# A change to a kernel

A Trainium2 kernel in raw Bass. Each change is traced through the code before it is run; then its result is given, and at the end why.

## The kernel

This version passes the check below. Parts that the changes do not touch are left out, as marked.

~~~python
import math
from contextlib import ExitStack
import concourse.bass as bass
from concourse import mybir
F32 = mybir.dt.float32
F32R = mybir.dt.float32r
BF16 = mybir.dt.bfloat16
I32 = mybir.dt.int32
ALU = mybir.AluOpType
ACT = mybir.ActivationFunctionType
AX = mybir.AxisListType
P = 128
BATCH, SEQ, D = 4, 2048, 256
TILES = SEQ // P
CHUNK = 512
CHUNKS = SEQ // CHUNK
KC = D // P
EPS = 1e-5
HEADS, HD, FIELD = 16, 16, 512
LAST = FIELD - 2
EXPERTS, EHD = 16, 64
QKV = 3 * EHD
INNER, STATE, TAPS = 512, 16, 4
# ... lines 24 to 29 stand in the diff
    kpad = nc.dram_tensor("kernel_rows", (HEADS, 640), F32).ap()
    x2_dram = nc.dram_tensor("x_after_layer0", (BATCH, SEQ, D), F32).ap()
    x2T_dram = nc.dram_tensor("xT_after_layer0", (BATCH, D, SEQ), F32).ap()
    bc_dram = nc.dram_tensor("bc_rows", (2 * STATE, SEQ), F32).ap()
    top = ExitStack()
    with top:
        copies = {}
        def tile(stack, name, shape, dt=F32):
            copies[name] = copies.get(name, 0) + 1
            named = name if copies[name] == 1 else f"{name}_{copies[name]}"
            return stack.enter_context(nc.sbuf_tensor(named, shape, dt))
        sems = {}
        def sem(name):
            if name not in sems:
                sems[name] = nc.alloc_semaphore(name=name)
            return sems[name]
        def clear(names_before):
            numbers = [h.num for n, h in sems.items() if n not in names_before]
            nc.gpsimd.sem_clear(range(min(numbers), max(numbers) + 1))
# ... lines 49 to 52 left out
        PS = top.enter_context(nc.psum_tensor("PS", [P, 8 * CHUNK], F32))
        def bank(i, n=1):
            return PS[:, i * CHUNK:(i + n) * CHUNK]
# ... lines 56 to 58 left out
        half_pow = tile(top, "half_pow", [P, TILES])
        def layer_norm(name, s, tok, xT=None, tiles=TILES, tr_bank=6, times=1):
            stats = tile(s, name + "_stats", [P, tiles, 6])
# ... lines 62 to 66 left out
            tr_copied = sem(name + "_tr_copied")
            class Steps:
                done = norm_done
                copied = tr_copied
                @staticmethod
# ... lines 72 to 78 stand in the diff
                    dve.drain()
                    if times == 2:
                        dve.tensor_scalar(var[:, 4 * g:4 * g + 4], mv[:, 4 * g:4 * g + 4, 1], 1.0 + EPS, EPS * EPS,
                                          ALU.mult, ALU.add).then_inc(var_ready, 1)
                    else:
                        dve.tensor_scalar(var[:, 4 * g:4 * g + 4], mv[:, 4 * g:4 * g + 4, 1], EPS, None,
                                          ALU.add).then_inc(var_ready, 1)
                @staticmethod
                def root(pool, g):
                    pool.wait_ge(var_ready, g + 1)
                    w = slice(4 * g, 4 * g + 4)
                    pool.tensor_tensor(rstd[:, w], var[:, w], eps_pow[:, w], ALU.pow).then_inc(rstd_ready, 1)
                @staticmethod
                def scale(dve, g, to=None):
                    dve.wait_ge(rstd_ready, g + 1)
                    for i in range(4 * g, 4 * g + 4):
                        last = dve.tensor_scalar((tok if to is None else to)[:, i, :], tok[:, i, :], mv[:, i, 0:1], rstd[:, i:i + 1],
                                                 ALU.subtract, ALU.mult)
                    last.then_inc(norm_done, 1)
                @staticmethod
                def transpose(pe, g):
                    pe.wait_ge(norm_done, g + 1)
                    for p in (2 * g, 2 * g + 1):
                        if p >= 2:
                            pe.wait_ge(tr_copied, p - 1)
                        for k in range(KC):
                            for j in range(2):
                                o = bank(tr_bank + p % 2)[:, k * 256 + j * P:k * 256 + (j + 1) * P]
                                last = pe.transpose(o, tok[:, 2 * p + j, k * P:(k + 1) * P], ident[:, :])
                        last.then_inc(tr_ready, 1)
# ... lines 109 to 116 left out
        with nc.Block() as block:
            c0, c1 = sem("const_zeroed"), sem("const_ready")
            @block.gpsimd
            def _(pool):
                pool.memset(ident[:, :], 0.0)
                pool.memset(ones[:, :], 1.0)
                pool.memset(eps_pow[:, :], -0.5)
                pool.memset(half_pow[:, :], 0.5).then_inc(c0, 1)
                pool.wait_ge(c0, 1)
                pool.affine_select(out=ident[:, :], in_=ident[:, :], compare_op=ALU.not_equal, fill=1.0,
                                   base=0, pattern=[[-1, P]], channel_multiplier=1).then_inc(c1, 1)
        layer0(nc, t, out, top, tile, sem, sems, clear, release, bank, ident, ones, half_pow, layer_norm, kpad, x2_dram,
               x2T_dram)
        layer1(nc, t, out, top, tile, sem, sems, clear, bank, ident, ones, layer_norm, x2_dram, x2T_dram,
               bc_dram)
def layer0(nc, t, out, top, tile, sem, sems, clear, release, bank, ident, ones, half_pow, layer_norm, kpad, x2_dram,
           x2T_dram):
    with ExitStack() as L:
# ... lines 135 to 138 left out
        bq = tile(L, "bq", [P, 4 * KC])
        bg_half = tile(L, "bg_half", [P, KC])
        bout = tile(L, "bout", [P, D])
        toep = tile(L, "toep", [P, HEADS, FIELD])
        cct = tile(L, "cct", [P, KC, D])
        simn = tile(L, "simn", [P, KC, P])
# ... lines 145 to 147 left out
        xT = tile(L, "xT", [P, KC, SEQ])
        with ExitStack() as s:
            freq, damp, phase = (tile(s, n, [HEADS, 1]) for n in ("freq", "damp", "phase"))
            ti = tile(s, "ti", [HEADS, FIELD], I32)
            tf = tile(s, "tf", [HEADS, FIELD])
            ang = tile(s, "ang", [HEADS, FIELD])
            turns = tile(s, "turns", [HEADS, FIELD])
            decay = tile(s, "decay", [HEADS, FIELD])
            krow = tile(s, "krow", [HEADS, 640])
# ... lines 157 to 160 left out
            sim = tile(s, "sim", [P, KC, EXPERTS])
            simsq = tile(s, "simsq", [P, KC, EXPERTS])
            simr = tile(s, "simr", [P, EXPERTS])
            gts = tile(s, "gts", [P, EXPERTS])
            wmoh_in = tile(s, "wmoh_in", [P, KC, EXPERTS * QKV])
# ... lines 166 to 171 stand in the diff
            pw, m1, kst, tl = sem("setup_pow"), sem("setup_mm"), sem("kernel_stored"), sem("toep_loaded")
            with nc.Block() as block:
                @block.sync
                def _(sp):
                    for dst, name in ((freq, "wave_frequency"), (damp, "wave_damping"), (phase, "wave_phase")):
# ... lines 177 to 180 left out
                    with nc.allow_non_contiguous_dma(reason="a bias, once"):
                        sp.dma_start(bq[:, :], t["bqkvg"].rearrange("(m p) -> p m", p=P)).then_inc(small, 16)
# ... lines 183 to 185 left out
                    sp.dma_start(kpad, krow[:, :]).then_inc(kst, 16)
                    sp.dma_start(xT[:, :, :], t["xT"][0].rearrange("(k p) n -> p k n", p=P)).then_inc(big, 16)
                    sp.dma_start(bout[:, :], t["bout"].partition_broadcast(P)).then_inc(big, 16)
                    sp.dma_start(wout[:, :, :], t["WoutT"].rearrange("(k p) n -> p k n", p=P)).then_inc(big, 16)
                    sp.wait_ge(kst, 16)
                    sp.dma_start(toep[:, :, :], bass.AP(tensor=kpad.tensor, offset=0,
                                                        ap=[[1, P], [640, HEADS], [1, FIELD]])).then_inc(tl, 16)
                    sp.wait_ge(big, 16 * 4)
                @block.gpsimd
# ... lines 195 to 201 stand in the diff
                                       base=0, pattern=[[-1, P]], channel_multiplier=1).then_inc(c_mask, 1)
                    pool.wait_ge(v1, 7)
                    pool.tensor_tensor(simr[:, :], simr[:, :], half_pow[:, 0:EXPERTS], ALU.pow).then_inc(pw, 1)
                @block.scalar
                def _(act):
                    act.wait_ge(small, 16 * 7)
                    act.mul(bg_half[:, :], bq[:, 3 * KC:4 * KC], 0.5)
                    act.activation(gate_sig[:, :], gts[:, :], ACT.Tanh, scale=0.5)
                    act.activation(sm[:, 0:1], damp[:, :], ACT.Abs).then_inc(a1, 1)
                    act.wait_ge(a1, 1)
                    act.activation(sm[:, 1:2], sm[:, 0:1], ACT.Exp, scale=-1.0).then_inc(a1, 1)
                    act.wait_ge(a1, 2)
                    act.activation(sm[:, 2:3], sm[:, 1:2], ACT.Ln, bias=1.0).then_inc(a1, 1)
                    act.wait_ge(v1, 2)
                    act.activation(decay[:, :], tf[:, :], ACT.Exp, scale=sm[:, 3:4]).then_inc(a1, 1)
                    act.wait_ge(v1, 3)
                    act.activation(fc[:, :], fc[:, :], ACT.Exp, accum_out=sm[:, 6:7]).then_inc(a1, 1)
# ... lines 219 to 226 left out
                def _(dve):
# ... lines 228 to 234 left out
                    dve.tensor_scalar(sm[:, 3:4], sm[:, 3:4], -1.0, None, ALU.mult).then_inc(v1, 1)
# ... lines 236 to 287 left out
                    for k in range(KC):
                        dve.tensor_tensor(simn[:, k, 0:EXPERTS], sim[:, k, :], simr[:, :], ALU.mult)
                    dve.wait_ge(m1, 2)
                    for k in range(KC):
                        dve.tensor_tensor(cct[:, k, :].rearrange("p (i d) -> p i d", d=HD),
                                          bank(1 + k)[:, 0:HEADS].unsqueeze(2).broadcast_to([P, HEADS, HD]),
                                          dm[:, :].unsqueeze(1).broadcast_to([P, HEADS, HD]), ALU.mult)
# ... lines 295 to 300 left out
                def _(pe):
                    pe.wait_ge(sq_ready, 1)
                    for k in range(KC):
                        last = pe.matmul(bank(0)[:, 0:EXPERTS], ones[:, :], simsq[:, k, :],
                                         start=(k == 0), stop=(k == KC - 1))
                    last.then_inc(m1, 1)
                    fr = fcx[:, :, :].rearrange("i j d -> i (j d)")
                    for k in range(KC):
                        last = pe.matmul(bank(1 + k)[:, 0:HEADS], fr[:, k * P:(k + 1) * P],
                                         ident[0:HEADS, 0:HEADS], start=True, stop=True)
                    last.then_inc(m1, 1)
        outside = set(sems)
        tok = tile(L, "tok", [P, TILES, D])
        ss, rs = tile(L, "ss", [P, TILES]), tile(L, "rs", [P, TILES])
# ... lines 315 to 414 stand in the diff
                    for k in range(KC):
# ... lines 416 to 427 stand in the diff
                    for j in range(4):
                        h = c * 8 + 2 * j + e
                        last = pe.matmul(bank(4 + c)[32 * j:32 * j + 32, sc * P:FIELD], dpad[:, sc, h, :],
                                         toep[:, h, 0:FIELD - sc * P], start=(q == 0), stop=(q == len(steps) - 1),
                                         tile_position=(0, 32 * j))
                last.then_inc(cv, 1)
            pe.wait_ge(cvc, KC)
            for m in range(KC):
                for k in range(KC):
                    last = pe.matmul(bank(6 + m), cct[:, k, m * P:(m + 1) * P], conv[:, k, :],
                                     start=(k == 0), stop=(k == KC - 1))
                last.then_inc(fcr, 1)
            for i in range(TILES):
                pe.wait_ge(wd, i // 4 + 1)
                if i >= 5:
                    pe.wait_ge(su, i - 4)
                for k in range(KC):
                    last = pe.matmul(bank(i % 5)[:, 0:D],
                                     qg[:, k, i * P:(i + 1) * P], wout[:, k, :], start=(k == 0), stop=(k == KC - 1))
                last.then_inc(mm, 1)
                if i in (10, 14):
                    ln1.transpose(pe, (i - 10) // 4)
            logits(0)
            logits(1)
            ln1.transpose(pe, 2)
# ... lines 453 to 458 stand in the diff
            for g in range(TILES // 4):
                act.wait_ge(ln1.done, g + 1)
                for i in range(4 * g, 4 * g + 4):
                    if i >= 2:
                        act.wait_ge(sr, i - 1)
# ... lines 464 to 489 stand in the diff
                dve.tensor_tensor(qg[:, m, 0:LAST + 1], qg[:, m, 0:LAST + 1], bank(6 + m)[:, 0:LAST + 1], ALU.mult)
            dve.drain()
            for n in range(CHUNKS):
                at = slice(max(LAST + 1, n * CHUNK), (n + 1) * CHUNK)
# ... lines 494 to 499 stand in the diff
                    dve.tensor_tensor(tok[:, i, :], tok[:, i, :], bank(i % 5)[:, 0:D], ALU.add).then_inc(su, 1)
                ln1.statistics(dve, g)
                if g:
# ... lines 503 to 509 stand in the diff
    q_parts = tile(heads, "q_parts", [P, SEQ], F32R)
    k_hi2 = tile(heads, "k_hi2", [P, SEQ], F32R)
    k_lo = tile(heads, "k_lo", [P, SEQ], F32R)
    v = tile(heads, "v", [P, TILES, P])
    with ExitStack() as g:
# ... lines 515 to 517 left out
        sp_, lr, lt, le, lx = (sem(n) for n in ("norm_root", "logits_mm", "logits_taken", "logits", "logits_exp"))
# ... lines 519 to 532 left out
        with nc.Block() as block:
            @block.gpsimd
            def _(pool):
                pool.memset(v[:, :, EHD:P], 0.0)
                for i in range(TILES):
                    pool.wait_ge(hi, i + 1)
                    if i >= 2:
                        pool.wait_ge(pr, SLABS * (i - 1))
                    pool.tensor_tensor(xlo[:, i % 2, :, :], xT[:, :, i * P:(i + 1) * P],
                                       xhi[:, i % 2, :, :].bitcast(F32), ALU.subtract).then_inc(lo, 1)
                    if i == 1:
                        pool.memset(k_lo[:, :].bitcast(F32), 0.0).then_inc(kz, 1)
            @block.tensor
            def _(pe):
# ... lines 547 to 554 left out
                def logits(g):
                    for i in range(4 * g, 4 * g + 4):
                        at = (i - TILES // 2) * EXPERTS
# ... lines 558 to 560 left out
                    last.then_inc(lr, 1)
# ... lines 562 to 585 left out
            def _(dve):
                def low_parts(i):
                    at = slice(i * P, (i + 1) * P)
# ... lines 589 to 701 left out
    with ExitStack() as g:
# ... lines 703 to 706 left out
        scale = 1.0 / math.sqrt(EHD)
        sr, mr, pr, tr, tc, tc_first, pv, ou = (sem(n) for n in (
# ... lines 709 to 712 left out
        first = {i: min(n for n, x in enumerate(chunks) if x[0] == i) for i in range(TILES)}
        first[TILES] = len(chunks)
        with nc.Block() as block:
            @block.sync
            def _(sp):
                sp.dma_start(xT[:, :, :], t["xT"][(b + 1) % BATCH].rearrange("(k p) n -> p k n", p=P))\
                  .then_inc(sem("next_xT"), 16)
                sp.wait_ge(sem("next_xT"), 16)
# ... lines 721 to 727 left out
            def _(pe):
                def scores(i):
                    tile_q = slice(i * P, (i + 1) * P)
                    for n in range(first[i], first[i + 1]):
# ... lines 732 to 734 left out
                        at = slice(c * CHUNK, c * CHUNK + keys)
# ... lines 736 to 742 left out
                        last.then_inc(sr, 1)
# ... lines 744 to 754 left out
                for i in range(TILES):
                    if i + 1 < TILES:
                        scores(i + 1)
                    for n in range(first[i], first[i + 1]):
# ... lines 759 to 766 left out
                        last.then_inc(tr, 1)
# ... lines 768 to 771 left out
            def _(dve):
                def maximum(i):
                    for n in range(first[i], first[i + 1]):
                        _, c, keys = chunks[n]
                        dve.wait_ge(sr, n + 1)
# ... lines 777 to 783 left out
                    dve.tensor_scalar(mneg[:, i:i + 1], top, -scale, None, ALU.mult).then_inc(mr, 1)
# ... lines 785 to 794 left out
                for i in range(TILES):
# ... lines 796 to 799 left out
                    for n in range(first[i] + 1, first[i + 1]):
                        keys = chunks[n][2]
                        dve.wait_ge(tr, n + 1)
# ... lines 803 to 807 left out
            def _(act):
                for i in range(TILES):
                    act.wait_ge(mr, i + 1)
                    for n in range(first[i], first[i + 1]):
                        _, c, keys = chunks[n]
                        act.activation(prob[:, i % 2, c * CHUNK:c * CHUNK + keys], bank(c)[:, 0:keys], ACT.Exp,
                                       bias=mneg[:, i:i + 1], scale=scale, accum_out=den[:, i, c:c + 1])\
                           .then_inc(pr, 1)
                    n, keys = first[i], chunks[first[i]][2]
                    act.wait_ge(tr, n + 1)
                    if n >= 2:
                        act.wait_ge(pv, n - 1)
                    act.activation(probT[:, n % 2, 0:keys], bank(4 + n % 2)[:, 0:keys], ACT.Copy).then_inc(tc_first, 1)
    heads.close()
    with ExitStack() as g:
# ... lines 823 to 830 stand in the diff
            @block.sync
            def _(sp):
                for g in range(TILES // 4):
# ... lines 834 to 844 stand in the diff
                    if i >= 2:
                        pool.wait_ge(tr, 2 * i - 2)
                    pool.tensor_tensor(mix[:, i % 2, :, :],
                                       attn[:, i, :].unsqueeze(1).broadcast_to([P, EXPERTS, EHD]),
                                       rw[:, i, :].unsqueeze(2).broadcast_to([P, EXPERTS, EHD]), ALU.mult)\
                        .then_inc(mr, 1)
                    if i >= 6 and i % 4 == 2:
                        ln2.root(pool, (i - 6) // 4)
                ln2.root(pool, TILES // 4 - 1)
            @block.tensor
            def _(pe):
                def project(i):
                    pe.wait_ge(tc, 2 * i + 2)
                    if i >= 2:
                        pe.wait_ge(yu, i - 1)
                    for q, (x, part, k) in enumerate(passes):
                        last = pe.matmul(bank(4 + i % 2)[:, 0:D], x[:, i % 2, k, :], wo[part][:, k, :],
                                         start=(q == 0), stop=(q == len(passes) - 1))
                    last.then_inc(yr, 1)
                for i in range(TILES):
                    pe.wait_ge(mr, i + 1)
# ... lines 866 to 868 left out
                    for h in range(2):
                        for k in range(4 * h, 4 * h + 4):
                            last = pe.transpose(bank(2 * (i % 2) + h)[:, (k % 4) * P:(k % 4 + 1) * P],
                                                flat[:, k * P:(k + 1) * P], ident[:, :])
                        last.then_inc(tr, 1)
                    if i:
# ... lines 875 to 882 stand in the diff
                def add(i):
                    dve.wait_ge(yr, i + 1)
                    dve.tensor_tensor(tok[:, i, :], tok[:, i, :], bank(4 + i % 2)[:, 0:D], ALU.add).then_inc(yu, 1)
                def low_parts(i):
                    for h in range(2):
                        dve.wait_ge(th, 2 * i + h + 1)
                        if i >= 2:
                            dve.wait_ge(yr, i - 1)
# ... lines 891 to 894 left out
                for i in range(TILES):
                    low_parts(i)
                    if i:
                        add(i - 1)
                    if i and i % 4 == 0:
# ... lines 900 to 908 stand in the diff
                for i in range(TILES):
                    for h in range(2):
                        act.wait_ge(tr, 2 * i + h + 1)
                        if i >= 2:
                            act.wait_ge(yr, i - 1)
                        act.activation(mix_hi[:, i % 2, 4 * h:4 * h + 4, :],
                                       bank(2 * (i % 2) + h).rearrange("p (k n) -> p k n", k=4),
                                       ACT.Copy).then_inc(th, 1)
                    if i >= 9 and i % 4 == 1:
                        ln2.copy(act, (i - 9) // 4)
                ln2.copy(act, 2)
                ln2.copy(act, 3)
def layer1(nc, t, out, top, tile, sem, sems, clear, bank, ident, ones, layer_norm, x2_dram, x2T_dram, bc_dram):
    with ExitStack() as L:
        kept = tile(L, "kept", [P, MOE_TOK // P, D])
        with ExitStack() as W:
# ... lines 925 to 932 left out
            tok = tile(W, "tok1", [P, TILES, D])
            xT = tile(W, "x2T", [P, KC, SEQ])
            w_x_in, w_out, turned0 = shared[:, 0:2, :], shared[:, 2:4, :].rearrange("p a (c d) -> p (a c) d", d=D), shared
            first = First(sem)
            with ExitStack() as s:
# ... lines 938 to 950 left out
                def project(g, xT_ready, xT_parts, before=None, first=None):
                    return projection(nc, tile, sem, bank, ident, xT, w_x_in, w_dt, w_x, cw, cb, bdt, a_neg, bc_dram, u, dt,
                                      dtu, b_cols, turned0, tok, da, h, hc, c_sb, halo, bc, late_rows, xT_ready, xT_parts, before, first)
                def scan(g):
                    return selective_scan(nc, sem, bank, ident, tok, u, dt, dtu, b_cols, turned0, skip, a_neg, bc_dram,
                                          kept, da, h, hc, c_sb, state, late_rows)
                def finish(g, b, ahead, scanned):
                    return output(nc, b, ahead, g, tile, sem, bank, ident, tok, xT, w_z, w_x_in, w_out, t["W_in"], t["W_out"],
                                  dt, dtu, turned0, x2_dram, x2T_dram, kept, layer_norm, out, scanned)
                with ExitStack() as g:
                    J = project(g, first.xT, 1, None, first)
                    with nc.Block() as block:
                        @block.sync
                        def _(sp):
                            sp.dma_start(w_x_in[:, :, :], t["W_in"][:, 0:INNER].rearrange("(k p) n -> p k n", p=P))\
                              .then_inc(first.w_in, 16)
                            for half in range(2):
                                at = slice(half * HALF, (half + 1) * HALF)
                                sp.dma_start(xT[:, :, at], x2T_dram[BATCH - 1].rearrange("(k p) n -> p k n", p=P)[:, :, at])\
                                  .then_inc(first.xT[half], 16)
# ... lines 971 to 973 left out
                            with nc.allow_non_contiguous_dma(reason="a vector, once"):
                                sp.dma_start(dskip[:, :], t["D"].rearrange("(m p) -> p m", p=P)).then_inc(first.skip, 16)
# ... lines 976 to 979 left out
                        def _(pool):
                            J.gpsimd(pool)
                        @block.tensor
                        def _(pe):
                            J.tensor(pe)
                        @block.scalar
                        def _(act):
                            with nc.allow_non_contiguous_dma(reason="vectors, once"):
                                act.dma_start(cw[:, :, :], t["conv_w"].rearrange("(m p) j -> p m j", p=P))\
                                   .then_inc(first.conv, 16)
                                act.dma_start(cb[:, :], t["conv_b"].rearrange("(m p) -> p m", p=P)).then_inc(first.conv, 16)
                                act.dma_start(bdt[:, :], t["b_dt"].rearrange("(m p) -> p m", p=P)).then_inc(first.bias, 16)
                            act.dma_start(a_neg[:, :], t["A_log"].partition_broadcast(P)).then_inc(first.a_log, 16)
                            J.scalar(act)
                        @block.vector
                        def _(dve):
                            J.vector(dve)
                            dve.wait_ge(first.skip, 16)
                            for m in range(KI):
                                dve.tensor_scalar(skip[:, m, :], ident[:, :], dskip[:, m:m + 1], None, ALU.mult)
                clear(outside)
                with nc.Fori(0, BATCH - 1) as it:
                    with ExitStack() as g:
                        S = scan(g)
# ... lines 1004 to 1007 left out
                            def _(sp):
                                S.sync(sp)
                                O.sync(sp)
                                J.sync(sp)
                                J.stored(sp)
                            @block.gpsimd
                            def _(pool):
                                S.gpsimd(pool)
                                J.gpsimd(pool)
                                O.gpsimd(pool)
                            @block.tensor
                            def _(pe):
                                S.tensor(pe, O)
                                O.tensor(pe)
                                J.tensor(pe)
                            @block.scalar
                            def _(act):
                                S.scalar(act, O)
                                O.scalar(act)
                                J.scalar(act)
                            @block.vector
                            def _(dve):
                                S.vector(dve)
                                O.vector(dve)
                                J.vector(dve)
                    clear(outside)
                with ExitStack() as g:
                    S = scan(g)
# ... lines 1036 to 1038 left out
                        def _(sp):
                            S.sync(sp)
                            O.sync(sp)
                            O.stored(sp)
                        @block.gpsimd
                        def _(pool):
                            S.gpsimd(pool)
                            O.gpsimd(pool)
                        @block.tensor
                        def _(pe):
                            S.tensor(pe, O)
                            O.tensor(pe)
                        @block.scalar
                        def _(act):
                            S.scalar(act, O)
                            O.scalar(act)
                        @block.vector
                        def _(dve):
                            S.vector(dve)
                            O.vector(dve)
                            O.last_scale(dve)
# ... lines 1060 to 1064 left out
        self.conv, self.bias, self.a_log, self.skip = (sem(n) for n in ("taps_first", "b_dt_first", "a_log_first", "d_first"))
        self.a_exp, self.a_neg = sem("a_exp"), sem("a_neg")
        self.xT = [sem(f"first_x2T{half}") for half in range(2)]
def turned_at(turned0, dtu, q):
    return turned0[:, :, :] if q == 0 else dtu[:, :, (q - 1) * CHUNK:q * CHUNK]
def projection(nc, tile, sem, bank, ident, xT, w_x_in, w_dt, w_x, cw, cb, bdt, a_neg, bc_dram, u, dt, dtu, b_cols,
# ... lines 1071 to 1076 left out
    pr, cp, cv, uu, z = (sem(n) for n in (
# ... lines 1078 to 1082 left out
    units = [(half, m) for half in range(2) for m in range(KI)]
    U, AHEAD = 2 * KI, KI + 2
    bc_bank, dt_bank = [0, 2], [2, 0, 2, 0, 2, 0, 2, 0]
    class Steps:
# ... lines 1087 to 1099 left out
        def stored(sp):
# ... lines 1101 to 1109 left out
        def tensor(pe):
# ... lines 1111 to 1131 left out
            def bc_proj(half):
# ... lines 1133 to 1139 left out
                for k in range(KI):
                    for j in range(2):
                        n, rows = 2 * half + j, slice(2 * STATE * j, 2 * STATE * (j + 1))
# ... lines 1143 to 1278 left out
        def vector(dve):
            def conv(v):
# ... lines 1281 to 1293 left out
            def softplus(v):
                half, m = units[v]
                at = slice(half * HALF, (half + 1) * HALF)
# ... lines 1297 to 1324 left out
def selective_scan(nc, sem, bank, ident, tok, u, dt, dtu, b_cols, turned0, skip, a_neg, bc_dram, kept, da, h, hc, c_sb,
# ... lines 1326 to 1328 left out
    QUARTERS, N = CHUNKS, STATE
# ... lines 1330 to 1332 left out
    S = len(steps)
# ... lines 1334 to 1340 left out
    xt, xd, pd, br, dr, sd, sv, hr, yr, yd = (sem(n) for n in (
# ... lines 1342 to 1348 left out
    class Steps:
        all_scanned, y_kept, b_turned = (sd, KI * S), (yd, 4 * QUARTERS), (br, KI * (S - 1))
        y_kept_half, products = (yd, 4 * QUARTERS - 2), (hr, 2 * S)
        @staticmethod
        def tensor(pe, after):
            def place(x):
                kind, i, j = fills[number[x] - 4]
# ... lines 1356 to 1359 left out
            def turn(q, c):
                x = ("turn", q, c)
                place(x)
                for m in range(KI):
                    at = q * CHUNK + c * P
# ... lines 1365 to 1376 left out
            def fill(x):
                kind, i, j = x
# ... lines 1379 to 1382 left out
            def gather(s_, j):
# ... lines 1384 to 1393 left out
                if j == 1:
                    c, m = n // 4, n % 4
                    at = q * CHUNK + c * P
# ... lines 1397 to 1422 left out
        def scalar(act, after):
# ... lines 1424 to 1427 left out
            def times_b(s_, c):
# ... lines 1429 to 1434 left out
                act.activation(bt_at[s_ % 2][:, c, :], turned(q)[:, c, :], ACT.Copy,
                               scale=b_cols[:, 4 * q + c, n:n + 1]).then_inc(pd, 1)
# ... lines 1437 to 1495 left out
def output(nc, b, ahead, g, tile, sem, bank, ident, tok, xT, w_z, w_x_in, w_out, w_in_dram, w_out_dram, dt, dtu, turned0,
# ... lines 1497 to 1499 left out
    th = dtu[:, :, (CHUNKS - 1) * CHUNK:CHUNKS * CHUNK].rearrange("p (w j) n -> p w j n", w=2)
    xT_in = [sem(f"next_x2T{half}") for half in range(2)]
    pr, tr, yt, zu, mm, su, st = (sem(n) for n in ("z_proj", "z_silu", "y_turned", "z_used", "out_mm",
# ... lines 1503 to 1509 left out
    units = [(n, h) for n in range(CHUNKS) for h in range(KI // 2)]
    class Steps:
# ... lines 1512 to 1514 left out
        products = scanned.products
# ... lines 1516 to 1576 left out
        def vector(dve):
            def gate(u):
                n, h = units[u]
                at = slice(n * CHUNK, (n + 1) * CHUNK)
# ... lines 1581 to 1607 left out
        def sync(sp):
# ... lines 1609 to 1615 left out
            if ahead is not None:
                sp.dma_start(w_x_in, w_in_dram[:, 0:INNER].rearrange("(k p) n -> p k n", p=P)).then_inc(w_in_in, 16)
                for n in range(CHUNKS):
                    at = slice(n * CHUNK, (n + 1) * CHUNK)
# ... lines 1620 to 1627 left out
        def stored(sp):
            sp.wait_ge(st, 16 * TILES // 4)
    return Steps
def experts(nc, t, out, s, tile, sem, bank, ident, ones, tok, layer_norm):
    MT = MOE_TOK // P
    GU = 2 * MOE_F
    st = sem("moe_out_stored")
# ... lines 1635 to 1650 left out
    th = tile(s, "moe_th", [P, 2, KC, MOE_TOK])
    inter = tile(s, "inter", [P, 2, KC, MOE_TOK])
    inter_hi, inter_lo = (tile(s, "inter_" + part, [P, 3, KC, MOE_TOK], F32R) for part in ("hi", "lo"))
    ld, tr, xh, xl = sem("moe_loaded"), sem("x3_tr"), sem("x3_hi"), sem("x3_lo")
# ... lines 1655 to 1877 left out
~~~

## The check

Each version is built for the chip and then run in the instruction-level simulator with its race detector on. The run must end, and the outputs must be finite and agree with the reference within bounds. A version can fail by a data race, a semaphore race, a deadlock, NaN or inf, wrong values, a read of memory that it has not written, or a refusal by the build. The simulator fills memory that was never written with NaN and refuses most reads of bytes that still belong to an earlier tile.

## Change 1, to the kernel above

~~~diff
--- before.py
+++ after.py
@@ -24,6 +24,7 @@
 KI = INNER // P
 MOE_E, MOE_TOK, MOE_F = 8, 512, 256
 LIMIT, ALPHA = 7.0, 1.702
+STORES = 2 * 16 * TILES // 4
 MASKED = -1e30
 HALF = SEQ // 2
 def build_program(nc, t, out):
@@ -72,7 +73,13 @@
                 def statistics(dve, g):
                     dve.drain()
                     for i in range(4 * g, 4 * g + 4):
-                        dve.bn_stats(stats[:, i, :], tok[:, i, :])
+                        Steps.sums(dve, i)
+                    Steps.spread(dve, g)
+                @staticmethod
+                def sums(dve, i):
+                    dve.bn_stats(stats[:, i, :], tok[:, i, :])
+                @staticmethod
+                def spread(dve, g):
                     dve.drain()
                     for i in range(4 * g, 4 * g + 4):
                         dve.bn_aggr(mv[:, i, :], stats[:, i, :])
@@ -166,6 +173,7 @@
             wo_in = tile(s, "wo_in", [P, EXPERTS * EHD // P, D])
             hi_ready = sem("wmoh_hi_ready")
             small, big, c_zero, c_mask = sem("small_loaded"), sem("big_loaded"), sem("pads_zero"), sem("mask_ready")
+            stored = sem("x2_stored")
             moh_in, wo_loaded = sem("wmoh_loaded"), sem("wo_loaded")
             iota_ready, a1, v1 = sem("iota_ready"), sem("setup_act"), sem("setup_dve")
             sq_ready = sem("squares_ready")
@@ -195,7 +203,7 @@
                 def _(pool):
                     pool.iota(ti[:, :], pattern=[[1, FIELD]], base=0, channel_multiplier=0).then_inc(iota_ready, 1)
                     pool.memset(simn[:, :, EXPERTS:P], 0.0)
-                    pool.memset(krow[:, :], 0.0)
+                    pool.memset(krow[:, :], 0.0).then_inc(stored, STORES)
                     pool.memset(causal[:, :], 0.0).then_inc(c_zero, 1)
                     pool.wait_ge(c_zero, 1)
                     pool.affine_select(out=causal[:, :], in_=causal[:, :], compare_op=ALU.is_ge, fill=MASKED,
@@ -315,100 +323,77 @@
         with nc.Fori(0, BATCH) as b:
             with ExitStack() as s:
                 wave_branch(nc, t, b, s, tile, sem, bank, ident, tok, xT, wqkvg, bq, bg_half, bout, wout, toep,
-                            cct, layer_norm, simn, half_pow, ss, rs, tl)
+                            cct, layer_norm, simn, half_pow, ss, rs, tl, stored)
+            nc.gpsimd.sem_clear(stored)
             with ExitStack() as s:
                 head_mixture(nc, t, b, s, tile, sem, bank, ident, half_pow, tok, xT, wmoh, wo, simn, gate_sig, causal,
                              ident_bf, ss, rs,
-                             layer_norm, x2_dram, x2T_dram)
+                             layer_norm, x2_dram, x2T_dram, stored)
             clear(outside)
+        with nc.Block() as block:
+            @block.sync
+            def _(sp):
+                sp.wait_ge(stored, STORES)
         release(outside)
 def wave_branch(nc, t, b, s, tile, sem, bank, ident, tok, xT, wqkvg, bq, bg_half, bout, wout, toep, cct,
-                layer_norm, simn, half_pow, ss, rs, toep_loaded):
+                layer_norm, simn, half_pow, ss, rs, toep_loaded, stored):
     qg = tile(s, "qg", [P, KC, SEQ])
     dep = tile(s, "dep", [P, KC, FIELD])
     tail = tile(s, "tail", [P, KC, CHUNKS])
     dpad = tile(s, "dpad", [P, 4, HEADS, 32])
     conv = tile(s, "conv", [P, KC, FIELD])
     lastg = tile(s, "lastg", [P, KC])
-    first = s.enter_context(ExitStack())
-    dep_late = tile(first, "dep_late", [P, 2, CHUNK])
-    tmp = tile(first, "feat_tmp", [P, 2, 5, CHUNK])
-    qf = tile(first, "qf", [P, 2, CHUNK])
-    proj, feat, used = sem("proj_ready"), sem("feat_ready"), sem("proj_used")
+    dep_late = tile(s, "dep_late", [P, 2, CHUNK])
+    tmp = tile(s, "feat_tmp", [P, 2, 5, CHUNK])
+    qf = tile(s, "qf", [P, 2, CHUNK])
+    sq = tile(s, "sq", [P, 2, D])
+    ln1 = layer_norm("ln1", s, tok, xT)
+    kvp, qgp, kf, qgf = sem("kv_proj"), sem("qg_proj"), sem("k_feat"), sem("qg_feat")
+    vu, qu, rv, dz, tb = sem("v_used"), sem("q_used"), sem("cells_reversed"), sem("pads_cleared"), sem("tok_biased")
+    tr, trc, cv, cvc, fcr = (sem(n) for n in ("dep_tr", "dep_copied", "conv_ready", "conv_copied", "field_ready"))
+    wd, mm, su = sem("wave_done"), sem("wout_ready"), sem("wout_used")
+    sr, sp_, lr = (sem(n) for n in ("norm_sums", "norm_root", "logits_mm"))
     units = [(c, n) for c in range(KC) for n in range(CHUNKS)]
     with nc.Block() as block:
         @block.sync
         def _(sp):
+            sp.wait_ge(stored, STORES)
             sp.dma_start(tok[:, :, :], t["x"][b].rearrange("(i p) d -> p i d", p=P)).then_inc(sem("tok_in"), 16)
             sp.wait_ge(sem("tok_in"), 16)
         @block.gpsimd
         def _(pool):
-            pool.memset(dpad[:, :, :, :], 0.0)
+            pool.wait_ge(stored, STORES)
+            pool.memset(dpad[:, :, :, :], 0.0).then_inc(dz, 1)
             pool.wait_ge(sem("tok_in"), 16)
             pool.tensor_tensor(tok[:, :, :], tok[:, :, :], bout[:, :].unsqueeze(1).broadcast_to([P, TILES, D]),
-                               ALU.add)
+                               ALU.add).then_inc(tb, 1)
+            def norm(g):
+                w = slice(4 * g, 4 * g + 4)
+                pool.wait_ge(sr, 4 * g + 4)
+                pool.tensor_tensor(rs[:, w], ss[:, w], half_pow[:, w], ALU.pow).then_inc(sp_, 1)
+            for g in range(TILES // 4):
+                ln1.root(pool, g)
+                if g >= 2:
+                    norm(g - 2)
+            norm(TILES // 4 - 2)
+            norm(TILES // 4 - 1)
         @block.tensor
         def _(pe):
-            for u, (c, n) in enumerate(units):
-                if u >= 2:
-                    pe.wait_ge(used, u - 1)
-                for kind in range(4):
+            def products(u, kinds, ready):
+                c, n = units[u]
+                for kind in kinds:
                     m = kind * KC + c
                     for k in range(KC):
                         last = pe.matmul(bank(4 * (u % 2) + kind), wqkvg[:, k, m * P:(m + 1) * P],
                                          xT[:, k, n * CHUNK:(n + 1) * CHUNK], start=(k == 0), stop=(k == KC - 1))
-                last.then_inc(proj, 1)
-        @block.scalar
-        def _(act):
-            for u, (c, n) in enumerate(units):
-                act.wait_ge(proj, u + 1)
+                last.then_inc(ready, 1)
+            for u in range(len(units)):
                 if u >= 2:
-                    act.wait_ge(used, u - 1)
-                w = u % 2
-                q, k, g = bank(4 * w), bank(4 * w + 1), bank(4 * w + 3)
-                act.activation(tmp[:, w, 0, :], q, ACT.Exp, bias=bq[:, c:c + 1])
-                act.activation(tmp[:, w, 1, :], q, ACT.Relu, bias=bq[:, c:c + 1])
-                act.activation(tmp[:, w, 2, :], k, ACT.Exp, bias=bq[:, KC + c:KC + c + 1])
-                act.activation(tmp[:, w, 3, :], k, ACT.Relu, bias=bq[:, KC + c:KC + c + 1])
-                act.activation(tmp[:, w, 4, :], g, ACT.Tanh, bias=bg_half[:, c:c + 1], scale=0.5)\
-                   .then_inc(feat, 1)
-        @block.vector
-        def _(dve):
-            def reverse(c, sc):
-                cells = dep[:, c, sc * P:(sc + 1) * P]
-                dve.tensor_copy(conv[:, c, sc * P:(sc + 1) * P],
-                                bass.AP(tensor=cells.tensor, offset=cells.offset + P - 1,
-                                        ap=[list(cells.ap[0]), [-1, P]]))
-            for u, (c, n) in enumerate(units):
-                w, at = u % 2, slice(n * CHUNK, (n + 1) * CHUNK)
-                dve.wait_ge(feat, u + 1)
-                dve.drain()
-                dve.scalar_tensor_tensor(qf[:, 0, :], tmp[:, w, 0, :], 1.0, tmp[:, w, 1, :], ALU.min, ALU.add)
-                dve.scalar_tensor_tensor(qf[:, 1, :], tmp[:, w, 2, :], 1.0, tmp[:, w, 3, :], ALU.min, ALU.add)
-                dve.drain()
-                dve.scalar_tensor_tensor(qg[:, c, at], tmp[:, w, 4, :], 1.0, qf[:, 0, :], ALU.add, ALU.mult)
-                deposit = dep[:, c, :] if n == 0 else dep_late[:, w, :]
-                dve.scalar_tensor_tensor(deposit, bank(4 * w + 2), bq[:, 2 * KC + c:2 * KC + c + 1],
-                                         qf[:, 1, :], ALU.add, ALU.mult).then_inc(used, 1)
-                dve.drain()
-                dve.tensor_reduce(tail[:, c, n:n + 1], deposit[:, LAST if n == 0 else 0:CHUNK], AX.X, ALU.add)
-                if n == 0:
-                    for sc in range(FIELD // P - 1):
-                        reverse(c, sc)
-                if n == CHUNKS - 1:
-                    dve.drain()
-                    dve.tensor_reduce(dep[:, c, LAST:LAST + 1], tail[:, c, :], AX.X, ALU.add)
-                    dve.drain()
-                    reverse(c, FIELD // P - 1)
-    tr, trc, cv, cvc, fcr = (sem(n) for n in ("dep_tr", "dep_copied", "conv_ready", "conv_copied", "field_ready"))
-    wd, mm, su = sem("wave_done"), sem("wout_ready"), sem("wout_used")
-    sr, sp_, lr = (sem(n) for n in ("norm_sums", "norm_root", "logits_mm"))
-    first.close()
-    sq = tile(s, "sq", [P, 2, D])
-    ln1 = layer_norm("ln1", s, tok, xT)
-    with nc.Block() as block:
-        @block.tensor
-        def _(pe):
+                    pe.wait_ge(vu, u - 1)
+                products(u, (1, 2), kvp)
+                if u >= 2:
+                    pe.wait_ge(qgf, u - 1)
+                products(u, (0, 3), qgp)
             def logits(g):
                 pe.wait_ge(ln1.copied, 2 * g + 2)
                 for i in range(4 * g, 4 * g + 4):
@@ -416,12 +401,20 @@
                         last = pe.matmul(bank(5)[:, i * EXPERTS:(i + 1) * EXPERTS], xT[:, k, i * P:(i + 1) * P],
                                          simn[:, k, 0:EXPERTS], start=(k == 0), stop=(k == KC - 1))
                 last.then_inc(lr, 1)
+            pe.wait_ge(vu, 7)
+            pe.wait_ge(qgf, 7)
             for sc in range(4):
+                if sc == 0:
+                    pe.wait_ge(rv, 7)
+                elif sc == 3:
+                    pe.wait_ge(rv, 8)
                 for c in range(KC):
                     last = pe.transpose(bank(sc)[:, c * P:(c + 1) * P], conv[:, c, sc * P:(sc + 1) * P], ident[:, :])
                 last.then_inc(tr, 1)
             pe.wait_ge(trc, 4)
             pe.wait_ge(toep_loaded, 16)
+            pe.wait_ge(vu, 8)
+            pe.wait_ge(qgf, 8)
             for c in range(KC):
                 steps = [(0, 0)] + [(e, sc) for sc in range(1, 4) for e in range(2)] + [(1, 0)]
                 for q, (e, sc) in enumerate(steps):
@@ -453,6 +446,23 @@
             ln1.transpose(pe, 3)
         @block.scalar
         def _(act):
+            for u, (c, n) in enumerate(units):
+                w = u % 2
+                q, k, g = bank(4 * w), bank(4 * w + 1), bank(4 * w + 3)
+                act.wait_ge(kvp, u + 1)
+                if u == 0:
+                    act.wait_ge(stored, STORES)
+                if u >= 2:
+                    act.wait_ge(vu, u - 1)
+                act.activation(tmp[:, w, 2, :], k, ACT.Exp, bias=bq[:, KC + c:KC + c + 1])
+                act.activation(tmp[:, w, 3, :], k, ACT.Relu, bias=bq[:, KC + c:KC + c + 1]).then_inc(kf, 1)
+                act.wait_ge(qgp, u + 1)
+                if u >= 2:
+                    act.wait_ge(qu, u - 1)
+                act.activation(tmp[:, w, 0, :], q, ACT.Exp, bias=bq[:, c:c + 1])
+                act.activation(tmp[:, w, 1, :], q, ACT.Relu, bias=bq[:, c:c + 1])
+                act.activation(tmp[:, w, 4, :], g, ACT.Tanh, bias=bg_half[:, c:c + 1], scale=0.5)\
+                   .then_inc(qgf, 1)
             for c in range(KC):
                 act.wait_ge(cv, c + 1)
                 act.activation(conv[:, c, :], bank(4 + c), ACT.Copy).then_inc(cvc, 1)
@@ -464,26 +474,57 @@
                     act.activation(sq[:, i % 2, :], tok[:, i, :], ACT.Square, accum_out=ss[:, i:i + 1])\
                        .then_inc(sr, 1)
                 ln1.copy(act, g)
-        @block.gpsimd
-        def _(pool):
-            def norm(g):
-                w = slice(4 * g, 4 * g + 4)
-                pool.wait_ge(sr, 4 * g + 4)
-                pool.tensor_tensor(rs[:, w], ss[:, w], half_pow[:, w], ALU.pow).then_inc(sp_, 1)
-            for g in range(TILES // 4):
-                ln1.root(pool, g)
-                if g >= 2:
-                    norm(g - 2)
-            norm(TILES // 4 - 2)
-            norm(TILES // 4 - 1)
         @block.vector
         def _(dve):
+            def reverse(c, sc):
+                cells = dep[:, c, sc * P:(sc + 1) * P]
+                return dve.tensor_copy(conv[:, c, sc * P:(sc + 1) * P],
+                                       bass.AP(tensor=cells.tensor, offset=cells.offset + P - 1,
+                                               ap=[list(cells.ap[0]), [-1, P]]))
+            def deposit_unit(u):
+                c, n = units[u]
+                w = u % 2
+                dve.wait_ge(kf, u + 1)
+                if u == 0:
+                    dve.wait_ge(stored, STORES)
+                dve.drain()
+                dve.scalar_tensor_tensor(qf[:, 1, :], tmp[:, w, 2, :], 1.0, tmp[:, w, 3, :], ALU.min, ALU.add)
+                dve.drain()
+                deposit = dep[:, c, :] if n == 0 else dep_late[:, w, :]
+                dve.scalar_tensor_tensor(deposit, bank(4 * w + 2), bq[:, 2 * KC + c:2 * KC + c + 1],
+                                         qf[:, 1, :], ALU.add, ALU.mult).then_inc(vu, 1)
+                dve.drain()
+                dve.tensor_reduce(tail[:, c, n:n + 1], deposit[:, LAST if n == 0 else 0:CHUNK], AX.X, ALU.add)
+                if n == 0:
+                    for sc in range(FIELD // P - 1):
+                        reverse(c, sc).then_inc(rv, 1)
+                if n == CHUNKS - 1:
+                    dve.drain()
+                    dve.tensor_reduce(dep[:, c, LAST:LAST + 1], tail[:, c, :], AX.X, ALU.add)
+                    dve.drain()
+                    reverse(c, FIELD // P - 1).then_inc(rv, 1)
+            def gate_unit(u):
+                c, n = units[u]
+                w, at = u % 2, slice(n * CHUNK, (n + 1) * CHUNK)
+                dve.wait_ge(qgf, u + 1)
+                dve.scalar_tensor_tensor(qf[:, 0, :], tmp[:, w, 0, :], 1.0, tmp[:, w, 1, :], ALU.min, ALU.add)
+                dve.drain()
+                dve.scalar_tensor_tensor(qg[:, c, at], tmp[:, w, 4, :], 1.0, qf[:, 0, :], ALU.add, ALU.mult)\
+                   .then_inc(qu, 1)
+            U = len(units)
+            for u in range(U):
+                deposit_unit(u)
+                if u < U - 1:
+                    gate_unit(u)
+            dve.wait_ge(dz, 1)
             for sc in range(4):
                 dve.wait_ge(tr, sc + 1)
                 src = bank(sc)[:, 0:D].rearrange("p (j e d) -> p j e d", e=2, d=HD)
                 dst = dpad[:, sc, :, :].rearrange("p (j e) c -> p j e c", e=2)
                 dve.tensor_copy(dst[:, :, 0, 0:HD], src[:, :, 0, :])
                 dve.tensor_copy(dst[:, :, 1, HD:2 * HD], src[:, :, 1, :]).then_inc(trc, 1)
+            gate_unit(U - 1)
+            dve.drain()
             for m in range(KC):
                 dve.wait_ge(fcr, m + 1)
                 dve.tensor_copy(lastg[:, m:m + 1], bank(6 + m)[:, LAST:LAST + 1])
@@ -494,6 +535,7 @@
                 for m in range(KC):
                     op = dve.tensor_scalar(qg[:, m, at], qg[:, m, at], lastg[:, m:m + 1], None, ALU.mult)
                 op.then_inc(wd, 1)
+            dve.wait_ge(tb, 1)
             for g in range(TILES // 4):
                 for i in range(4 * g, 4 * g + 4):
                     dve.wait_ge(mm, i + 1)
@@ -503,7 +545,7 @@
                     ln1.scale(dve, g - 1)
             ln1.scale(dve, TILES // 4 - 1)
 def head_mixture(nc, t, b, s, tile, sem, bank, ident, half_pow, tok, xT, wmoh, wo, simn, gate_sig, causal, ident_bf,
-                 ss, rs, layer_norm, x2_dram, x2T_dram):
+                 ss, rs, layer_norm, x2_dram, x2T_dram, stored):
     rw = tile(s, "rw", [P, TILES, EXPERTS])
     attn = tile(s, "attn", [P, TILES, EHD])
     heads = s.enter_context(ExitStack())
@@ -823,8 +865,8 @@
         x2T = tile(g, "x2T_out", [P, KC, SEQ])
         mix = tile(g, "mix", [P, 2, EXPERTS, EHD])
         mix_hi, mix_lo = (tile(g, n, [P, 2, 8, P], F32R) for n in ("mix_hi", "mix_lo"))
-        mr, tr, th, tc, yr, yu, st = (sem(n) for n in (
-            "mix_ready", "mix_tr", "mix_hi_ready", "mix_lo_ready", "o_ready", "o_used", "x2_stored"))
+        mr, tr, th, tc, yr, yu = (sem(n) for n in (
+            "mix_ready", "mix_tr", "mix_hi_ready", "mix_lo_ready", "o_ready", "o_used"))
         passes = [(x, part, k) for k in range(8) for x, part in ((mix_hi, 0), (mix_hi, 1), (mix_lo, 0))]
         ln2 = layer_norm("ln2", g, tok, x2T)
         with nc.Block() as block:
@@ -834,11 +876,10 @@
                     rows = slice(4 * g * P, 4 * (g + 1) * P)
                     sp.wait_ge(ln2.done, g + 1)
                     sp.dma_start(x2_dram[b][rows, :].rearrange("(i p) d -> p i d", p=P),
-                                 tok[:, 4 * g:4 * g + 4, :]).then_inc(st, 16)
+                                 tok[:, 4 * g:4 * g + 4, :]).then_inc(stored, 16)
                     sp.wait_ge(ln2.copied, 2 * g + 2)
                     sp.dma_start(x2T_dram[b].rearrange("(k p) n -> p k n", p=P)[:, :, rows],
-                                 x2T[:, :, rows]).then_inc(st, 16)
-                sp.wait_ge(st, 2 * 16 * TILES // 4)
+                                 x2T[:, :, rows]).then_inc(stored, 16)
             @block.gpsimd
             def _(pool):
                 for i in range(TILES):
@@ -875,8 +916,8 @@
                         project(i - 1)
                     if i >= 9 and i % 4 == 1:
                         ln2.transpose(pe, (i - 9) // 4)
+                ln2.transpose(pe, 2)
                 project(TILES - 1)
-                ln2.transpose(pe, 2)
                 ln2.transpose(pe, 3)
             @block.vector
             def _(dve):
@@ -900,9 +941,15 @@
                         ln2.statistics(dve, i // 4 - 1)
                         if i > 4:
                             ln2.scale(dve, i // 4 - 2)
+                    if i == TILES - 2:
+                        ln2.scale(dve, TILES // 4 - 2)
+                    if i == TILES - 1:
+                        for n in range(TILES - 4, TILES - 1):
+                            ln2.sums(dve, n)
                 add(TILES - 1)
-                ln2.statistics(dve, TILES // 4 - 1)
-                ln2.scale(dve, TILES // 4 - 2)
+                dve.drain()
+                ln2.sums(dve, TILES - 1)
+                ln2.spread(dve, TILES // 4 - 1)
                 ln2.scale(dve, TILES // 4 - 1)
             @block.scalar
             def _(act):
~~~

### Trace

1. The diff, in order.
 - A constant `STORES = 2 * 16 * TILES // 4`.
 - `statistics` splits into `sums` (bn_stats for one tile) and `spread` (drain, bn_aggr, var). The leading drain stays in `statistics`.
 - A setup semaphore `stored` ("x2_stored"); the `krow` memset raises it by STORES.
 - The batch loop clears `stored` between the two branches, and a final block waits for it.
 - `wave_branch` merges two blocks into one. The temporaries now live as long as `sq` and `ln1`. New semaphores: kvp, qgp, kf, qgf, vu, qu, rv, dz, tb.
 - `head_mixture` counts its stores on `stored` and drops its own final wait.
 - Its tensor queue moves `ln2.transpose(pe, 2)` ahead of `project(15)`.
 - Its vector queue scales group 2 at i = 14, takes sums of tiles 12 to 14 at i = 15, then adds tile 15 and finishes.

2. `stored` values. STORES = 2*16*16//4 = 128. Each batch issues 4 groups x 2 DMAs x 16 = 128. The first batch finds 128 from the memset, which completes before the setup block ends. The clear on gpsimd follows the wave block, where SP, Pool, ACT and DVE have all waited. The next increments come in the last block of `head_mixture`, with other blocks between. At 128 every one of the eight DMAs has landed; the Trainium skill's DMA page says that only the full count means so. The name is in `outside`, so `clear(outside)` leaves it alone. The count closes. Whether `sem_clear` takes a bare handle, and whether an increment of 128 is encodable, does not show in the printed lines.

3. Do stores still in flight meet writes of the next batch? They read `tok` and `x2T_out`. SP waits before loading `tok`, and Pool waits before `dpad`. ACT waits at u = 0 before `tmp`, and DVE waits at u = 0 before `qf`, `dep` and `conv`. PE writes only PSUM. After the last batch a block waits for 128 before layer 1 reads the DRAM copies. This closes.

4. Projection banks. Unit u uses banks 4w to 4w+3 with w = u % 2. At u = 2, `pe.wait_ge(vu, 1)` means that deposit 0 has read bank 2, and that deposit waited `kf` 1, so ACT has read bank 1. `pe.wait_ge(qgf, 1)` covers banks 0 and 3. At u = 7 the values are 6 and 6, which cover unit 5. For the transposes into banks 0 to 3, `vu` 7 and `qgf` 7 cover unit 6. For the convolution in banks 4 and 5, and the `cct` matmuls in banks 6 and 7, both at 8 cover unit 7. No bank conflict.

5. `tmp` reuse. ACT at u waits `vu` u-1 for slots 2 and 3, and `qu` u-1 for slots 0, 1 and 4. `deposit_unit` drains between reading `tmp` and the op that raises `vu`. `gate_unit` does the same between `qf[:, 0]` and `qu`. Between successive gates there is a `deposit_unit` with drains, including between gate 6 and gate 7. After gate 7 a drain precedes the read of `qg`. This closes.

6. `rv` counts. u = 0 gives 3, u = 3 gives 4, u = 4 gives 7, u = 7 gives 8. Transposes sc 0 to 2 need both channels' first three blocks, which is 7; sc 3 needs 8. DVE then waits for `tr`, and PE does not need gate 7 before that transpose (its waits are `vu` 7, `qgf` 7 and `rv` 8). `qgf` 8 needs `qu` 6, from gate 5. No cycle. `dz` orders the `dpad` memset and `tb` the bias add before `tok` is updated.

7. Space. The wave phase grows by `sq` (2*2*256*2 = 2048 bytes) and under 1 KiB of `ln1` tiles. The shapes of the resident expert weights are left out, so no total can be formed.

8. The reordered PE tail. `ln2.transpose(pe, 2)` waits for `norm_done` 3, raised by `scale(2)` at DVE i = 14. That needs `rstd_ready` 3, from Pool `root(2)` at i = 14 ((14-6)//4 = 2). That root needs `var_ready` 3, from `statistics(2)` at DVE i = 12. `add(13)`, ahead of the scale, needs `yr` 14, which `project(13)` gives inside the PE loop at i = 14. For p = 4 and 5 the transposes wait `tr_copied` 3 and 4, from ACT's `copy(1)` at i = 13. Then `project(15)` needs `tc` 32 from `low_parts(15)` and `yu` 14. No cycle. `add(15)` waits for `yr` 16 afterwards.

9. The vector tail at i = 15. The queue holds `low_parts(15)`, then `add(14)`:
 `dve.tensor_tensor(tok[:, i, :], tok[:, i, :], bank(4 + i % 2)[:, 0:D], ALU.add).then_inc(yu, 1)`.
 Next come `ln2.sums(dve, 12)`, `sums(dve, 13)` and `sums(dve, 14)`, each only `dve.bn_stats(stats[:, i, :], tok[:, i, :])`. Is the write of `tok[:, 14, :]` ordered before the `bn_stats` that reads it? The drain that once led every group stands in `statistics`, which is not called here. `sums` has none, and no wait lies between `add(14)` and `sums(14)`. The next drain comes after `add(15)`, which is too late.

10. Could a semaphore close it? `add(14)` raises `yu` to 15, and no DVE wait depends on that before the read. Program order is not enough: the Trainium skill's VectorE page says that its pipeline DRAIN does not make a same-engine read-after-write safe. The page measured that one intervening DVE op removed the stale data, and here `sums(12)` and `sums(13)` intervene. But that measurement is no ordering the detector can use. The kernel elsewhere places `dve.drain()` before such reads, and ACT waits on its own `a1` for them.

11. Tiles 12 and 13. `add(14)` waits `yr` 15, and `project(14)` waited `yu` 13, so `add(12)` is ordered. `add(13)` raises `yu` 14, which is waited for only by `project(15)`, so tile 13 depends on whether the omitted body of `low_parts` drains. Tile 14 does not depend on it, since `add(14)` follows `low_parts(15)`.

12. The remaining part. Before `sums(15)` a drain stands after `add(15)`, and `spread(3)` drains before bn_aggr. Both are ordered.

13. Weighing. The store counter, the merged wave block and the PE reorder hold. The fault met is the undrained read of `tok[:, 14, :]` by `bn_stats` behind `add(14)`, present on every schedule and in the first batch. The forecast is that the detector reports a data race between two DVE accesses to `tok`. The lesser doubts are the unseen space total and the `sem_clear` operand.

Verdict before the run: it fails with a data race (chance of passing: 13 in 100).

### Result

The version failed with a data race.

~~~text
RaceCondition: Single-core race (core 0)
READ(tok) without proper synchronization with prior op WRITE(tok) which is DVE instruction #725, but this READ is only synchronized with DVE instructions through #724.
Prior Instruction I-4395 : DVE TensorTensor wait:S[o_ready]>=14 out=[dt.float32@tok_set+3328:[[4096, 128], [1, 256]]] in=[dt.float32@tok_set+3328:[[4096, 128], [1, 256]], dt.float32@PS_set+2560:[[4096, 128], [1, 256]]] op=AluOpType.add  update:S[o_used]++1
Current Instruction I-4410 : DVE BNStats out=[dt.float32@ln2_stats_set+78:[[96, 128], [1, 6]]] in=[dt.float32@tok_set+3328:[[4096, 128], [1, 256]]] 
~~~

## Trying a fix

Steps 9 and 11 found this fault: offsets 3328 = 13 * 256 and 78 = 13 * 6 name tile 13, so `add(13)` (#725, `o_ready` 14) races with `sums(13)`. Tile 14 shares the gap. One `dve.drain()` before the three early sums must order both adds.

~~~diff
--- before.py
+++ after.py
@@ -945,4 +945,5 @@
                         ln2.scale(dve, TILES // 4 - 2)
                     if i == TILES - 1:
+                        dve.drain()
                         for n in range(TILES - 4, TILES - 1):
                             ln2.sums(dve, n)
~~~

The drain follows `add(14)` and precedes the sums of tiles 12 to 14, so all their `tok` writes are ordered. Tile 15 and `spread` keep their own drains. No count, tile or cross-engine wait changes, so no deadlock or space risk is added. What remains is a fault hidden behind this one, most likely where the second batch meets the deferred stores and the clear of `stored`; the printed waits appear to cover these. Chance of passing: 86 in 100.

The patched version passed the check.

The pass confirms that the drain cures the reported race, and no further fault showed in the simulator; the patched version was not run on a chip. "Steps 9 and 11 found this fault" overstates: step 9 named tile 14 only, and step 11 left tile 13 open. The early sums stay ahead of `add(15)`, but now start only once `add(14)` has finished. Tile 14's share of the drain was not run alone.

## Why change 1 failed

The message and the Trainium skill's VectorE page give the rule: the flush after each op does not make a same-engine read-after-write safe. Before the change, `ln2.statistics(dve, TILES // 4 - 1)` began with `dve.drain()`, after `add(15)`, and so covered all four tiles.

On a chip, harm is unlikely: `add(14)` and `sums(12)` stand between. That rests on a measurement, not a guarantee, and no chip ran this.

The trace in hindsight. The forecast of a data race on `tok` was right. Step 9 decided it, with the drain that `sums` lacks. Step 13 is false in "The fault met is the undrained read of `tok[:, 14, :]`": the pair reported is on tile 13, which is read earlier on the queue. Step 11 had rightly cleared tile 12 and left tile 13 open on the omitted body of `low_parts`; the message settles that nothing there orders it. The patched version's pass closes step 7's doubt over space and step 2's doubts over `sem_clear` and the increment of 128, since it keeps all three. The other counts (128, `rv` 7 and 8, `tr_copied` 3 and 4) recompute correctly.

To carry over. When a helper that begins with a drain is split so that part of it can be called earlier, check each new call for a drain, or a wait that can pass only once that write has completed, between the last write of each element and its read, even on one VectorE queue.
